# A change to a kernel

A Trainium2 kernel in raw Bass. Each change is traced through the code before it is run; then its result is given, and at the end why.

## The inputs

From the reference program:

~~~python
kernel_name = 'mk_recurrent_d2_jaxref_r8_03f8a8'
~~~

The reference program's inputs, by name, type and shape:

~~~text
L0_attn_x: float32 [8, 512, 128]
L0_attn_Wz: float32 [128, 128]
L0_attn_bz: float32 [128]
L0_attn_Wx: float32 [128, 128]
L0_attn_bx: float32 [128]
L0_attn_WB: float32 [128, 16]
L0_attn_bB: float32 [16]
L0_attn_WC: float32 [128, 16]
L0_attn_bC: float32 [16]
L0_attn_Wdt: float32 [128, 128]
L0_attn_bdt: float32 [128]
L0_attn_A_log: float32 [128, 16]
L0_attn_Wout: float32 [128, 128]
L0_attn_bout: float32 [128]
L0_ffn_router_w: float32 [8, 128]
L0_ffn_w1_w: float32 [8, 512, 128]
L0_ffn_w1_b: float32 [8, 512]
L0_ffn_w2_w: float32 [8, 128, 512]
L0_ffn_w2_b: float32 [8, 128]
L0_ffn_wg_w: float32 [8, 512, 128]
L0_ffn_wg_b: float32 [8, 512]
L1_attn_WQ: float32 [128, 128]
L1_attn_WK: float32 [128, 128]
L1_attn_WV: float32 [128, 128]
L1_ffn_w_ln1: float32 [128]
L1_ffn_Wq: float32 [128, 1024]
L1_ffn_Wkva: float32 [128, 48]
L1_ffn_Wkvb: float32 [16, 512]
L1_ffn_Wo: float32 [1024, 128]
L1_ffn_w_ln2: float32 [128]
L1_ffn_Wgate: float32 [128, 8]
L1_ffn_expert_bias: float32 [8]
L1_ffn_Wg: float32 [8, 128, 64]
L1_ffn_Wu: float32 [8, 128, 64]
L1_ffn_Wd: float32 [8, 64, 128]
L1_ffn_sWg: float32 [1, 128, 64]
L1_ffn_sWu: float32 [1, 128, 64]
L1_ffn_sWd: float32 [1, 64, 128]
~~~

## The kernel

This version passes the check below. Parts that the changes do not touch are left out, as marked.

~~~python
from contextlib import ExitStack
import numpy as np
import concourse.bass as bass
from concourse import mybir
ALU = mybir.AluOpType
ACT = mybir.ActivationFunctionType
AX = mybir.AxisListType.X
F32 = mybir.dt.float32
BF16 = mybir.dt.bfloat16
F32R = mybir.dt.float32r
U32 = mybir.dt.uint32
P = 128
B, L = 8, 512
J = L // P
# ... lines 15 to 21 left out
MT = E * I1 // P
# ... lines 23 to 32 left out
WEIGHTS = [
    ("ident", [P, P]), ("sel_bc", [96, 32]), ("mask", [P, P]), ("mask_t", [P, P]), ("cos", [P, L]), ("sin", [P, L]),
    ("one_row", [P, 1]), ("lower", [P, E * E]), ("sel_den", [P, 4]), ("sel_comb", [3 * E, MT * P]),
# ... lines 36 to 38 left out
    ("before", [P, P]), ("ones", [P, P]), ("steps", [P, T]), ("tiles", [P, NT]),
# ... lines 40 to 42 left out
    ("router1", [P, E]), ("bias1", [P, E]), ("wg1", [P, (MT + 1) * P]), ("wu1", [P, MT * P]), ("wd1", [P, (MT + 1) * P]),
# ... lines 44 to 46 left out
LAYER0_ONLY = {"before", "ones", "steps", "tiles", "router0"}
# ... lines 48 to 50 left out
FIRST = ("ident", "router0")
COUNTS = ("before", "ones", "steps", "tiles")
# ... lines 53 to 70 left out
        bank = [ctx.enter_context(nc.psum_tensor(f"bank{i}", [P, 2, L], F32)) for i in range(4)]
        def bk(i):
            return bank[i // 2][:, i % 2, :]
# ... lines 74 to 121 left out
    def link(ins):
        count[0] += 1
        ins.then_inc(sem, 1)
        eng.wait_ge(sem, count[0])
# ... lines 126 to 142 left out
class Scan:
# ... lines 144 to 175 left out
    def take_dt(self, act, b, at):
        af, v, s, c = self.nc.scalar.activation, self.v, self.s, self.c
# ... lines 178 to 183 left out
        af(v["log_dt"][:], v["log_dt"][:], ACT.Exp, scale=-1.0).then_inc(s["sc_exp"], 1)
# ... lines 185 to 187 left out
    def take_z(self, act, b, at):
# ... lines 189 to 191 left out
        self.nc.scalar.activation(self.v["z"][:], at, ACT.Tanh, bias=self.half_bz[:], scale=0.5).then_inc(self.s["sc_z"], 1)
    def decay(self, act, b, k, landed=None):
# ... lines 194 to 198 left out
        for j in range(PER):
            state = PER * k + j
            last = self.nc.scalar.activation(self.v["a"][:, n % 2, j, 1:L], self.v["dt"][:, 1:L], ACT.Exp,
                                             scale=self.neg_a[:, state:state + 1])
# ... lines 203 to 252 left out
        to = v["ub"] if k >= 1 else v["y"]
# ... lines 254 to 272 left out
def route(nc, sems_of_stage, bk, c, x, xs, t):
# ... lines 274 to 277 left out
    with ExitStack() as own:
# ... lines 279 to 295 left out
        slot = sb("slot", [P, T, E])
# ... lines 297 to 318 left out
        with nc.Block() as block:
            @block.sync
            def _(sp):
# ... lines 322 to 338 left out
                late = 0
                for name, _ in WEIGHTS:
                    if name in ("wg1", "wu1"):
                        sp.dma_start(c[name][:, 0:MT * P], w[name][:, 0:MT * P]).then_inc(t["late_in"], 16)
                        shared = MT * P + (I1 if name == "wg1" else 0)
                        sp.dma_start(c["wg1"][:, shared:shared + I1], w[name][:, MT * P:MT * P + I1]).then_inc(t["late_in"], 16)
                        late += 2
                    elif name in LATE:
                        load(name, t["late_in"])
                        late += 1
# ... lines 349 to 354 left out
                late += 1
# ... lines 356 to 358 left out
                for b in range(SCANNED, B):
                    sp.wait_ge(s["xnt_ready"], b + 1)
                    sp.dma_start(t["xnt_d"][b], xn_t_all[:, b * L:(b + 1) * L]).then_inc(t["late_in"], 16)
                    late += 1
# ... lines 363 to 368 left out
                for table, name, first_half, second_half in tables:
                    for low in (0, 64):
# ... lines 371 to 373 left out
                        late += 3
                for low in (0, 64):
                    for table, name, half in ((t["cos_q"], "cos", even), (t["sin_q"], "sin", odd)):
                        rows = w[name][half, :].unsqueeze(1).to_broadcast([16, 4, L])
                        sp.dma_start(table[low:low + 64, :], rows).then_inc(t["late_in"], 16)
                        late += 1
                sp.wait_ge(s["rows_out"], 16 * B)
                sp.wait_ge(s["rows16_in"], 64)
                sp.wait_ge(t["late_in"], 16 * late)
            @block.tensor
            def _(pe):
                mm = nc.tensor.matmul
                pe.wait_ge(s["first_in"], 16 * len(FIRST))
                for b in range(B + 1):
                    if b < B:
# ... lines 389 to 391 left out
                        for j in range(J):
                            last = nc.tensor.transpose(bk(b % 4)[:, j * P:(j + 1) * P], rows_all[:, b * J + j, :], c["ident"][:])
# ... lines 394 to 407 left out
                nc.tensor.transpose(bk(3)[:, 0:E * XB // P], bias_rows[:, :],
                                    c["ident"][0:E * XB // P, 0:E * XB // P]).then_inc(s["cols_psum"], 1)
                pe.wait_ge(s["others_in"], 16 * len(OTHERS))
                nc.tensor.transpose(bk(2)[:, 0:P], c["wq1"][:], c["ident"][:])
                nc.tensor.transpose(bk(2)[:, P:2 * P], c["wk1"][:], c["ident"][:]).then_inc(s["weights_psum"], 1)
# ... lines 413 to 444 left out
            def _(act):
                af = nc.scalar.activation
                act.wait_ge(s["eps_ready"], 1)
                for b in range(B + 1):
# ... lines 449 to 451 left out
                    if b >= 1:
                        act.wait_ge(s["xnt_psum"], b)
                        af(xn_t_all[:, (b - 1) * L:b * L], bk((b - 1) % 4), ACT.Copy).then_inc(s["xnt_ready"], 1)
# ... lines 455 to 461 left out
                af(counted[:], bk(5)[:, 0:P], ACT.Copy).then_inc(s["counted_ready"], 1)
                af(lane[:], bk(5)[:, P:P + 1], ACT.Copy).then_inc(s["lane_ready"], 1)
                scan.logarithm(act, 0)
                act.wait_ge(s["cols_psum"], 1)
                af(t["bcol"][:], bk(3)[:, 0:E * XB // P], ACT.Copy).then_inc(s["cols_ready"], 1)
                act.wait_ge(s["weights_psum"], 1)
                af(c["wq1"][:], bk(2)[:, 0:P], ACT.Copy, scale=float(P) ** -0.5)
                af(c["wk1"][:], bk(2)[:, P:2 * P], ACT.Copy).then_inc(s["weights_ready"], 1)
                act.wait_ge(s["latent_psum"], 1)
                latent = bk(1)[:, 0:H * LAT].rearrange("p (t pp par f) -> p t par pp f", t=2, pp=4, par=2)
                for tile in range(2):
                    for par in range(2):
                        last = af(wq_kind[:, 2, tile, 64 * par:64 * par + 64].rearrange("p (f pp) -> p pp f", pp=4),
                                  latent[:, tile, par, :, :], ACT.Copy)
                last.then_inc(s["latent_ready"], 1)
                act.wait_ge(s["both_psum"], 1)
                af(wqk1[:], bk(2)[:, 2 * P:3 * P], ACT.Copy).then_inc(s["both_ready"], 1)
# ... lines 479 to 482 left out
                for n in range(4):
                    last = af(wvo[32 * n:32 * n + LAT, :, :], bk(2)[32 * n:32 * n + LAT, :].rearrange("p (g f) -> p g f", g=4), ACT.Copy)
                last.then_inc(s["values_ready"], 1)
                act.wait_ge(s["lane_ready"], 1)
                for part in range(PARTS):
                    lo, hi = part * T // PARTS, (part + 1) * T // PARTS
                    act.wait_ge(s["tile_ready"], part + 1)
                    for i in range(lo, hi):
                        af(named[:, i, :, 0, :], at_tile[:, i, :, :], ACT.Copy, scale=float(i))
                    af(named[:, lo:hi, :, 1, :], at_tile[:, lo:hi, :, :], ACT.Copy, scale=lane[:]).then_inc(s["named_ready"], 1)
            @block.gpsimd
            def _(pool):
# ... lines 495 to 516 left out
                g_.tensor_copy(t["ident16"][:], c["ident"][:])
# ... lines 518 to 631 left out
def experts0(nc, sems_of_stage, bk, c, xs, ys, t):
# ... lines 633 to 635 left out
    with ExitStack() as own:
# ... lines 637 to 661 left out
        with nc.Block() as block:
# ... lines 663 to 687 left out
            def _(pe):
                mm = nc.tensor.matmul
                def turn_rows(w):
# ... lines 691 to 694 left out
                    for i in range(2):
                        last = nc.tensor.transpose(bk(4)[:, i * P:(i + 1) * P], xrow[:, 2 * w + i, :], c["ident"][:])
# ... lines 697 to 759 left out
            def _(act):
                af = nc.scalar.activation
                def take_rows(w):
# ... lines 763 to 765 left out
                    af(xcol[:, w % 3, :], bk(4)[:, 0:ROWS], ACT.Copy).then_inc(s["xcol_ready"], 1)
                def take_outputs(w):
                    act.wait_ge(s["down_psum"], 2 * (w + 1))
                    af(flat(yrow[:, 2 * w:2 * w + 2, :]), bk(5)[:, 0:ROWS], ACT.Copy).then_inc(s["yrow_ready"], 1)
# ... lines 770 to 789 left out
                def late(m):
                    at = chunk_due(m)
                    return m >= 2 and at is not None and at[1] % 2 == 0
# ... lines 793 to 795 left out
                for m in range(NT + 2):
# ... lines 797 to 800 left out
                    if late(m):
# ... lines 802 to 804 left out
                    if not late(m):
# ... lines 806 to 885 left out
WHEN = dict(
    gather=-27, fetch=-23, weigh_first=-23, combine=-22, silu0=-21, end0=-20, roots=-20, norm=-19, turn_xn=-18, scale=-18, turn_xr=-17,
# ... lines 888 to 890 left out
    heads_a=29, heads_b=30, squares=31, roots2=31, scale2=32, turn2=33, router=35, rank=38, gates_a=38, gates_b=39, ups_a=39, ups_b=40,
    turn_gates=41, gate_hidden=44, down_a=46, down_b=47, final=48, result=49)
# ... lines 893 to 907 left out
ROWS_KEPT = 3
DENS, INVERT, SPREAD, TAKE = 7, 8, 8, 11
def layer1(nc, sems_of_stage, bk, bank, c, x, ys, out, t):
# ... lines 911 to 915 left out
    with ExitStack() as own:
# ... lines 917 to 919 left out
        xn = sb("xn", [P, ROWS_KEPT, J, P])
# ... lines 921 to 929 left out
        srow = sb("srow", [P, 2, J, P])
# ... lines 931 to 948 left out
        x2 = sb("x2", [P, J, P])
        hm = sb("hm", [P, MT + 1, L])
# ... lines 951 to 954 left out
        ahead_bc = (x2[:].rearrange("p j d -> p (j d)"), srow[:, 0, :, :].rearrange("p j d -> p (j d)"))
        q1 = work_a
        xm, xm_t, ffn = work_a, work_b, work_a
        def rows_of(tile):
            return tile[:].rearrange("p (j d) -> p j d", j=J)
        names = ("x_in moe0_ready tanh0_ready grow_ready var_ready rstd_ready rrms_ready xn_ready xnt_psum xnt_ready xr_ready xrt_psum xrt_ready "
# ... lines 961 to 963 left out
                 "att_psum x2_ready ssq_ready rrms2_ready xm_ready xmt_psum xmt_ready logits_psum logits_used shifted exp_ready gates_ready "
                 "gates_psum gates_t_ready gates_out gates_in g1_psum silu1_ready u1_psum hm1_ready hm_ready moe_psum moe_ready tanh_ready "
                 "out_ready stored dve_chain pool_chain moe0_parts tanh0_parts grow_parts pick_ready half0_ready shift_ready "
                 "ahead_in ahead_psum ahead_taken ahead_exp ahead_ln ahead_sum ahead_bc_out ahead_x_out ahead_dt_out x_landed dt_landed")
        s = dict(zip(names.split(), sems_of_stage(" ".join("l1_" + n for n in names.split()), own, taken)))
        max_in = sems_of_stage("l1_max_in0 l1_max_in1", own, taken)
        q_in = sems_of_stage("l1_q_in0 l1_q_in1", own, taken)
        rows_gathered = t["rows_gathered"]
        first_rows = sems_of_stage(" ".join(f"l1_first_rows{j}" for j in range(J)), own, taken)
        key_groups = (((0, 0),), ((1, 0), (3, 3 * P)), ((2, 0),))
        KG = len(key_groups)
        query_groups = (((3, 0),), ((2, 0), (0, 3 * P)), ((1, 0),))
        def due(slot, what):
            b, rest = divmod(slot - WHEN[what], SLOTS)
            return b if rest == 0 and 0 <= b < B else None
        def late(slot, what, by=3):
            b = due(slot - by, what)
            return b if b == B - 2 else b if (b := due(slot, what)) != B - 2 else None
        def hidden_at(b, n):
# ... lines 983 to 988 stand in the diff
            m = 2 * b + tile
            if kind < 2:
                eng.wait_ge(s["rope_ready"], 2 * m + kind + 1)
            else:
                eng.wait_ge(s["lat_ready"], m + 1)
            if m >= 3 and kind == 0:
                eng.wait_ge(s["st_psum"], 12 * (m - 2))
            for par in range(2):
                low = 64 * par + 16 * kind
                eng.dma_start(q_all[low:low + 16, m % 3, :, :].bitcast(F32),
                             query_rows_of[tile][64 * par:64 * par + 64, kind, :]).then_inc(q_in[tile], 16)
        def scan_start(b):
            return SCAN_START + SCAN_STRIDE * NC * (b - SCANNED)
        def scan_due(slot, what):
            for b in range(SCANNED, B):
                after, bank_of = SCAN_PIECES[scan_start(b) % SLOTS][what]
                if slot == scan_start(b) + after and not (b >= AHEAD and what in ONLY_FIRST):
                    return b, bank_of
# ... lines 1007 to 1016 left out
        with nc.Block() as block:
            @block.sync
            def _(sp):
                def fetch_x(b):
                    if b >= 3:
                        sp.wait_ge(s["out_ready"], b - 2)
# ... lines 1023 to 1071 left out
                def store(b):
                    sp.wait_ge(s["out_ready"], b + 1)
                    sp.dma_start(out[b].rearrange("(j p) d -> p j d", p=P), rows_of(ffn)).then_inc(s["stored"], 16)
                fetch_x(0)
                for slot in range(SLOT0, SLOT1):
# ... lines 1077 to 1123 left out
                    if (b := late(slot, "result", 8)) is not None:
# ... lines 1125 to 1127 left out
            def _(pe):
                mm = nc.tensor.matmul
                tr = nc.tensor.transpose
                ident = c["ident"]
                held = {}
                def claim(n, taker, count):
                    if n in held:
                        pe.wait_ge(*held[n])
                    held[n] = (taker, count)
                    return bk(n)
# ... lines 1138 to 1141 left out
                def ahead_entries():
                    pe.wait_ge(s["ahead_in"], 16 * (B - AHEAD))
                    pe.wait_ge(scan.s["sc_rows"], SCANNED)
                    to = claim(7, s["ahead_taken"], 1)
# ... lines 1146 to 1221 left out
                def turn_maxima(quad):
                    pe.wait_ge(s["max_used"], 6 * (quad + 1))
                    to = claim(7, s["nmt_ready"], quad + 1)
                    tr(to[0:4 * J, 0:P], neg_max[:, quad % 2, :, :].rearrange("p h i -> p (h i)"), ident[:]).then_inc(s["nmt_psum"], 1)
                def rows_to_t(to, rows, sem):
                    for j in range(J):
                        last = tr(to[:, j * P:(j + 1) * P], rows[:, j, :], ident[:])
                    last.then_inc(s[sem], 1)
                def queries(b, tile):
                    if b == 0:
                        keep_clock(bk(2), 6 if tile == 0 else 8)
                    pe.wait_ge(s["xrt_ready"], b + 1)
                    for kind in range(2):
                        last = mm(claim(5 + kind, s["rope_used"], 2 * b + tile + 1), wq_kind[:, kind, tile, :], xr_t[:],
                                  start=True, stop=True)
                    last.then_inc(s["rope_psum"], 1)
                def latents(b, tile):
                    mm(claim(6 + tile, s["lat_ready"], 2 * b + tile + 1), wq_kind[:, 2, tile, :], xr_t[:],
                       start=True, stop=True).then_inc(s["lat_psum"], 1)
                def gate_part(b, n, to):
                    taken = (s["silu1_ready"], (MT + 1) * b + n + 1) if n < MT else (s["hm1_ready"], hidden_at(b, MT))
                    mm(claim(to, *taken), c["wg1"][:, n * P:(n + 1) * P], xm_t[:],
                       start=True, stop=True).then_inc(s["g1_psum"], 1)
                def up_part(b, n, to):
                    mm(claim(to, s["hm1_ready"], hidden_at(b, n)), c["wu1"][:, n * P:(n + 1) * P], xm_t[:],
                       start=True, stop=True).then_inc(s["u1_psum"], 1)
# ... lines 1248 to 1254 stand in the diff
                              start=(g == 0 and j == 0), stop=(g == 3 and j == J - 1))
                def last_reciprocals():
                    turned_dens = claim(6, s["den_ready"], 1)
                    wide = claim(7, s["yn_ready"], QUADS)
                    rows = o[:, (QUADS - 1) % HEADS_KEPT, :]
                    pe.wait_ge(s["o_ready"], QUADS)
                    for j in range(J):
                        last = mm(turned_dens[:, 4 * j:4 * j + 4], rows[:, j * P:(j + 1) * P], ident[:, LAT:P:32], start=True, stop=True)
                    last.then_inc(s["den_psum"], 1)
                    pe.wait_ge(s["yn_ready"], QUADS - 2)
                    for j in range(J):
                        for g in range(2):
                            heads_part(bk(2), B - 1, g, j)
                    pe.wait_ge(s["den_ready"], 1)
                    for j in range(J):
                        for h in range(4):
                            last = mm(wide[32 * h:32 * h + 32, j * P:(j + 1) * P], prob[:, j, h:h + 1].to_broadcast([P, 32]), ident[:],
                                      start=True, stop=True)
# ... lines 1273 to 1277 left out
                    last.then_inc(s["att_psum"], 1)
                    down_part(B - 2, 2, bk(5))
                    down_part(B - 2, 3, bk(5)).then_inc(s["moe_psum"], 1)
                def last_experts():
# ... lines 1282 to 1286 left out
                    pe.wait_ge(s["x2_ready"], B)
                    up_part(b, 1, 2)
                    pe.wait_ge(s["gates_ready"], B)
                    for j in range(J):
                        last = tr(bk(3)[0:E, j * P:(j + 1) * P], gates[:, j, :], ident[:])
# ... lines 1292 to 1296 left out
                    for n, to in enumerate((4, 1, 0, 2)):
                        mm(claim(to, s["hm_ready"], B + n), pick_two[:, n * P:(n + 1) * P], gates_t, start=True, stop=True).then_inc(s["wide_psum"], 1)
                def last_down():
                    b = B - 1
                    to = claim(5, s["moe_ready"], B)
                    pe.wait_ge(s["hm1_ready"], (MT + 1) * B)
                    for n in (MT, 0, 1, 2, 3):
                        if n < MT:
                            pe.wait_ge(s["hm_ready"], B + n)
                        for j in range(J):
                            last = mm(to[:, j * P:(j + 1) * P], hm[:, n, j * P:(j + 1) * P], c["wd1"][:, n * P:(n + 1) * P],
                                      start=(n == MT and j == 0), stop=(n == MT - 1 and j == J - 1))
                    last.then_inc(s["moe_psum"], 1)
                scan.project_out(pe, SCANNED - 1, bk(2))
                for slot in range(SLOT0, SLOT1):
# ... lines 1312 to 1323 left out
                    if slot == LAST_SLOT + 1:
                        down_part(B - 2, 1, bk(5))
                        last_reciprocals()
                    if (quad := quad_due(slot, 6 - LEAD)) is not None:
                        turn_maxima(quad)
                    if (at := scan_due(slot, "out")) is not None:
                        scan.project_out(pe, at[0], claim(at[1], scan.s["sc_rows"], at[0] + 1))
                    if (at := scan_due(slot, "z")) is not None:
                        if at[0] >= AHEAD:
                            pe.wait_ge(s["xts_in"], 16 * (at[0] - SCANNED + 1))
                        scan.project("z", claim(at[1], scan.s["sc_z"], at[0] + 1), xn_ts[:])
                    if (at := scan_due(slot, "bc")) is not None:
                        pe.wait_ge(s["xts_in"], 16 * (at[0] - SCANNED + 1))
                        scan.project("bc", claim(at[1], scan.s["sc_bc"], at[0] + 1), xn_ts[:])
                    if (at := scan_due(slot, "dt")) is not None:
                        scan.project("dt", claim(at[1], scan.s["sc_dtr"], at[0] + 1), xn_ts[:])
                    if (at := scan_due(slot, "x")) is not None:
                        scan.project("x", claim(at[1], scan.s["sc_u"], at[0] + 1), xn_ts[:])
                    if (b := due(slot, "heads_a")) is not None and b < B - 1:
                        to = claim(5, s["x2_ready"], b + 1)
                        pe.wait_ge(s["yn_ready"], 4 * b + 3)
# ... lines 1345 to 1350 stand in the diff
                            last = heads_part(bk(5), b, 3, j)
                        last.then_inc(s["att_psum"], 1)
                    if slot == WHEN["ahead"]:
                        ahead_entries()
                        ahead_steps(AHEAD, B - 1)
                    if (b := due(slot, "turn_xn")) is not None:
                        to = claim(7, s["xnt_ready"], b + 1)
                        if b == 0:
                            keep_clock(to, 10)
                        pe.wait_ge(s["xn_ready"], b + 1)
                        rows_to_t(to, xn[:, b % ROWS_KEPT, :, :], "xnt_psum")
                        if b == 0:
                            ahead_steps(B - 1, B)
                    if (b := due(slot, "turn_xr")) is not None:
                        pe.wait_ge(s["xr_ready"], b + 1)
                        rows_to_t(claim(6, s["xrt_ready"], b + 1), xr, "xrt_psum")
                    if (b := due(slot, "turn2")) is not None:
                        to = claim(7, s["xmt_ready"], b + 1)
                        if b == B - 1:
# ... lines 1370 to 1372 left out
                    if (b := due(slot, "key")) is not None:
# ... lines 1374 to 1376 left out
                        mm(claim(5, s["k_used"], b + 1), wk_kind[:, 0, :], xr_t[:], start=True, stop=True)
                        mm(claim(6, s["k_used"], b + 1), wk_kind[:, 1, :], xr_t[:], start=True, stop=True).then_inc(s["k_psum"], 1)
                    if (b := due(slot, "router")) is not None:
                        pe.wait_ge(s["xmt_ready"], b + 1)
                        to = claim(7, s["logits_used"], b + 1)
# ... lines 1382 to 1392 left out
                    if (b := due(slot, "values")) is not None:
                        if b == 0:
                            keep_clock(bk(2), 7)
                        to = claim(5, s["vaug_ready"], b + 1)
# ... lines 1397 to 1414 left out
                    if (b := due(slot, "turn_gates")) is not None and b < B - 1:
                        pe.wait_ge(s["gates_ready"], b + 1)
                        to = claim(6, s["gates_t_ready"], b + 1)
                        tr(to[0:J * E, 0:P], gates[:].rearrange("p j e -> p (j e)"), ident[:]).then_inc(s["gates_psum"], 1)
                    if (b := due(slot, "qk1")) is not None:
                        pe.wait_ge(s["xnt_ready"], b + 1)
                        mm(claim(5, s["qk1_ready"], b + 1), t["wqk1"][:], xn_t[:], start=True, stop=True).then_inc(s["qk1_psum"], 1)
                        to = claim(7, s["v1_ready"], b + 1)
# ... lines 1423 to 1425 left out
                    if (b := due(slot, "scores1")) is not None:
                        pe.wait_ge(s["qk1_ready"], b + 1)
                        for g in range(KG):
                            to = claim(5 + g, s["p1_ready"], 3 * b + g + 1)
# ... lines 1430 to 1434 left out
                    if (b := due(slot, "turn1")) is not None:
                        pe.wait_ge(s["p1_ready"], 3 * b + 3)
                        for g in range(KG):
                            to = claim(5 + g, s["pt_ready"], 3 * b + g + 1)
                            for kt, at in key_groups[g]:
                                for i in range(kt, J):
                                    gi, col = {3: (0, 0), 2: (1, 0), 0: (1, 3 * P), 1: (2, 0)}[i]
                                    last = tr(to[:, at + (i - kt) * P:at + (i - kt + 1) * P], p1[:, gi, col + kt * P:col + (kt + 1) * P], ident[:])
                            last.then_inc(s["pt_psum"], 1)
                    if (b := due(slot, "average1")) is not None:
                        pe.wait_ge(s["pt_ready"], 3 * b + 3)
                        pe.wait_ge(s["v1_ready"], b + 1)
                        to = claim(5, s["srow_ready"], b + 1)
                        for i in range(J):
                            for kt in range(i + 1):
                                gk, col = {0: (0, 0), 1: (1, 0), 3: (1, 3 * P), 2: (2, 0)}[kt]
                                last = mm(to[:, i * P:(i + 1) * P], p1_t[:, gk, col + (i - kt) * P:col + (i - kt + 1) * P], v1[:, kt, :],
                                          start=(kt == 0), stop=(kt == i))
                        last.then_inc(s["av1_psum"], 1)
# ... lines 1454 to 1466 stand in the diff
                        pe.wait_ge(s["hm_ready"], B - 1)
                        down_part(B - 2, 0, to)
            @block.scalar
            def _(act):
                af = nc.scalar.activation
                def exponentials(slot):
                    kg = slot % 6 // 2
                    act.wait_ge(s["st_psum"], slot + 1)
                    if slot >= RING:
                        quad, r = divmod(slot - RING, 6)
                        act.wait_ge(s["av_done"], KG * quad + r // 2 + 1)
                    width = sum(L - kt * P for kt, _ in key_groups[kg])
                    af(probs[:, slot % RING, :, 0:width], bank[1][:, :, 0:width], ACT.Exp, scale=0.125).then_inc(s["p_ready"], 1)
                def take_quad(quad):
                    act.wait_ge(s["av_done"], KG * (quad + 1))
                    if quad >= HEADS_KEPT:
                        act.wait_ge(s["att_psum"], (quad - HEADS_KEPT) // 4 + 1)
                    af(o[:, quad % HEADS_KEPT, :], bk(4), ACT.Copy).then_inc(s["o_ready"], 1)
                def take_maxima(quad):
# ... lines 1486 to 1488 left out
                    af(neg_max_t[:, quad % 2, :], bk(7)[0:4 * J, 0:P], ACT.Copy).then_inc(s["nmt_ready"], 1)
                def latents(b, tile):
# ... lines 1491 to 1496 left out
                    af(query_rows_of[tile][:, 2, :], bk(6 + tile), ACT.Copy).then_inc(s["lat_ready"], 1)
                def silus(b, first, last_n, banks):
                    for n, at in zip(range(first, last_n), banks):
                        act.wait_ge(s["g1_psum"], (MT + 1) * b + n + 1)
                        if n == 0 and b == 0:
                            act.wait_ge(s["ahead_dt_out"], 16 * (B - AHEAD))
                        if n == 0 and b >= 1:
                            act.wait_ge(s["moe_psum"], b)
                        if n < MT:
# ... lines 1506 to 1523 left out
                for slot in range(SLOT0, SLOT1):
# ... lines 1525 to 1546 left out
                    if slot == WHEN["combine"]:
                        for j in range(J):
                            act.wait_ge(s["moe0_parts"], j + 1)
                            af(grow0[:, j, :], expert_out[:, 0, j, :], ACT.Tanh, scale=0.5).then_inc(s["tanh0_parts"], 1)
# ... lines 1551 to 1553 left out
                                take_ahead_x(AHEAD, B - 1)
                    if (b := due(slot, "weigh_first")) is not None and b >= 1:
                        act.wait_ge(rows_gathered, 16 * 2 * J * b)
                        for j in range(J):
                            last = af(expert_out[:, 0, j, :], expert_out[:, 0, j, :], ACT.Copy, scale=t["gate2"][:, 0, b * J + j:b * J + j + 1])
                        last.then_inc(s["half0_ready"], 1)
                    if (at := scan_due(slot, "dt")) is not None:
                        scan.take_dt(act, at[0], bk(at[1]))
                    if (at := scan_due(slot, "log")) is not None:
                        scan.logarithm(act, at[0])
                    if (at := chunk_due(slot, -1)) is not None:
                        scan.decay(act, *at, (s["dt_landed"], 16 * (at[0] - SCANNED)) if at[0] >= AHEAD else None)
                    if slot == WHEN["ahead_exp"]:
                        act.wait_ge(s["ahead_taken"], 9)
                        af(ahead_log, ahead_log, ACT.Exp, scale=-1.0).then_inc(s["ahead_exp"], 1)
                    if slot == WHEN["ahead_ln"]:
                        act.wait_ge(s["ahead_exp"], 1)
                        af(ahead_log, ahead_log, ACT.Ln, bias=1.0).then_inc(s["ahead_ln"], 1)
                        nc.scalar.preload_act_table(ACT.Exp)
# ... lines 1573 to 1578 stand in the diff
                        for j in range(J):
                            last = af(work_b[:, j * P:(j + 1) * P], x2_of(b)[:, j, :], ACT.Square, accum_out=ssq[:, j:j + 1])
                        last.then_inc(s["ssq_ready"], 1)
                    if (b := due(slot, "norm")) is not None and b >= 1:
                        act.wait_ge(s["shift_ready"], b)
                        if b >= ROWS_KEPT:
                            act.wait_ge(s["x2_ready"], b - ROWS_KEPT + 1)
                        for j in range(J):
                            last = af(xn[:, b % ROWS_KEPT, j, :], xt[:, b % 3, j, :], ACT.Identity, scale=rstd[:, j:j + 1], bias=shift[:, j:j + 1])
                        last.then_inc(s["xn_ready"], 1)
                    if (b := due(slot, "scale")) is not None and b >= 1:
                        act.wait_ge(s["xn_ready"], b + 1)
                        act.wait_ge(s["rrms_ready"], b + 1)
                        for j in range(J):
                            last = af(xr[:, j, :], xn[:, b % ROWS_KEPT, j, :], ACT.Copy, scale=rrms[:, j:j + 1])
                        last.then_inc(s["xr_ready"], 1)
                    if (b := due(slot, "scale2")) is not None and b < B - 1:
                        act.wait_ge(s["rrms2_ready"], b + 1)
                        if b >= 1:
                            act.wait_ge(s["stored"], 16 * b)
                        for j in range(J):
                            last = af(xm_of(b)[:, j, :], x2_of(b)[:, j, :], ACT.Copy, scale=rrms2[:, j:j + 1])
                        last.then_inc(s["xm_ready"], 1)
                    if (b := due(slot, "turn_xn")) is not None:
                        act.wait_ge(s["xnt_psum"], b + 1)
                        af(xn_t[:], bk(7), ACT.Copy).then_inc(s["xnt_ready"], 1)
# ... lines 1605 to 1607 left out
                    if (b := due(slot, "turn_xr")) is not None:
                        act.wait_ge(s["xrt_psum"], b + 1)
                        af(xr_t[:], bk(6), ACT.Copy, scale=c["ln1"][:]).then_inc(s["xrt_ready"], 1)
                        if b == 0:
                            take_ahead_dt(AHEAD + 1, B)
                    if (b := due(slot, "turn2")) is not None:
                        act.wait_ge(s["xmt_psum"], b + 1)
                        act.wait_ge(s["ssq_ready"], b + 1)
                        af(xm_t[:], bk(7), ACT.Copy, scale=c["ln2"][:]).then_inc(s["xmt_ready"], 1)
                    if (b := due(slot, "key")) is not None:
                        act.wait_ge(s["kk_ready"], b + 1)
                        af(kr[:, b % 2, :], kk[:, b % 2, :], ACT.Copy).then_inc(s["kr_ready"], 1)
# ... lines 1620 to 1625 left out
                    if (b := due(slot, "values")) is not None:
                        act.wait_ge(s["vaug_psum"], b + 1)
                        af(vaug[:, b % 2, :, 0:LAT], bk(5).rearrange("p (j f) -> p j f", j=J)[:, :, 0:LAT], ACT.Copy).then_inc(s["vaug_ready"], 1)
# ... lines 1629 to 1631 left out
                    if due(slot, "gates_a") == B - 1:
                        silus(B - 1, 0, 5, (7, 5, 6, 4, 1))
                        act.wait_ge(s["gates_psum"], B)
                        af(gates_t, bk(3)[0:E, :], ACT.Copy).then_inc(s["gates_t_ready"], 1)
                    elif (b := due(slot, "gates_a")) is not None:
                        silus(b, 0, 3, (7, 5, 6))
                    if (b := due(slot, "gates_b")) is not None and b < B - 1:
                        silus(b, 3, 5, (7, 5))
                    if (b := due(slot, "turn_gates")) is not None and b < B - 1:
                        act.wait_ge(s["gates_psum"], b + 1)
                        if b >= 1:
                            act.wait_ge(s["gates_out"], 16 * b)
                        af(gates_rows, bk(6)[0:J * E, 0:P], ACT.Copy).then_inc(s["gates_t_ready"], 1)
                    if (b := due(slot, "qk1")) is not None:
                        act.wait_ge(s["qk1_psum"], b + 1)
                        af(q1[:], bk(5), ACT.Copy).then_inc(s["qk1_ready"], 1)
                        act.wait_ge(s["v1_psum"], b + 1)
                        af(v1[:].rearrange("p j d -> p (j d)"), bk(7), ACT.Copy).then_inc(s["v1_ready"], 1)
                    if (b := due(slot, "turn1")) is not None:
                        act.wait_ge(q_in[1], 96 * (b + 1))
                        if b >= 2:
                            act.wait_ge(s["hm_ready"], b - 1)
                        for g in range(KG):
                            width = sum(L - kt * P for kt, _ in key_groups[g])
# ... lines 1656 to 1665 stand in the diff
                g_ = nc.gpsimd
                for slot in range(SLOT0, SLOT1):
                    if slot == LAST_SLOT + 1:
                        pool.wait_ge(s["p_ready"], SLOTS * B)
                        g_.tensor_copy(pick_two.rearrange("e (n w) -> e n w", n=E),
                                       c["ident"][32:32 + E, 32:32 + E].unsqueeze(2).to_broadcast([E, E, 64])).then_inc(s["pick_ready"], 1)
                        pool.wait_ge(s["pick_ready"], 1)
                    if slot == SCAN_START - 7:
                        for k in range(2):
                            for what in range(2):
                                scan.load_rows(pool, SCANNED, k, what)
                    for what, ahead in ((0, 7), (1, 5)):
                        if (at := chunk_due(slot, -ahead)) is not None and at > (SCANNED, 1):
                            if at == (SCANNED, 2) and what == 0:
                                pool.wait_ge(q_in[0], 96)
                            scan.load_rows(pool, *at, what, (s["ahead_bc_out"], 16 * (B - AHEAD)) if at[0] >= AHEAD else None)
                    if (b := due(slot, "gather")) is not None:
                        if b == 1:
                            pool.wait_ge(s["grow_parts"], J)
# ... lines 1685 to 1706 left out
            def _(dve):
# ... lines 1708 to 1757 left out
                def add_heads(b, at):
                    dve.wait_ge(s["att_psum"], b + 1)
                    v.tensor_tensor(x2_of(b), xn[:, b % ROWS_KEPT, :, :], bk(at).rearrange("p (j d) -> p j d", j=J), ALU.add).then_inc(s["x2_ready"], 1)
                def hidden(b, n, at):
                    dve.wait_ge(s["silu1_ready"], (MT + 1) * b + n + 1)
                    if n < MT:
                        dve.wait_ge(s["u1_psum"], MT * b + n + 1)
# ... lines 1765 to 1767 left out
                v.memset(hm[I1:P, MT, :], 0.0)
                scan.finish(dve, SCANNED - 1, bk(2))
                for slot in range(SLOT0, SLOT1):
# ... lines 1771 to 1790 left out
                    if slot == LAST_SLOT + 1:
# ... lines 1792 to 1797 left out
                        add_heads(B - 1, 2)
# ... lines 1799 to 1811 left out
                        dve.wait_ge(rows_gathered, 16 * 2 * J * b)
                        dve.wait_ge(s["half0_ready"], b)
                        for j in range(J):
                            last = v.scalar_tensor_tensor(expert_out[:, 0, j, :], expert_out[:, 1, j, :],
                                                          t["gate2"][:, 1, b * J + j:b * J + j + 1],
                                                          expert_out[:, 0, j, :], ALU.mult, ALU.add)
                        last.then_inc(s["moe0_ready"], 1)
                    if (b := due(slot, "end0")) is not None and b >= 1:
                        dve.wait_ge(s["tanh0_ready"], b)
                        v.scalar_tensor_tensor(grow0[:], grow0[:], 1.0, expert_out[:, 0, :, :], ALU.add, ALU.mult).then_inc(s["grow_ready"], 1)
                        dve.wait_ge(s["grow_ready"], b)
                        dve.wait_ge(scan.s["sc_rows"], b + 1)
                        link(v.scalar_tensor_tensor(grow0[:], t["scan"]["rows"][:, b % 3, :, :], 0.5, grow0[:], ALU.mult, ALU.mult))
                        dve.wait_ge(s["x_in"], 16 * (b + 1))
                        link(v.tensor_tensor(xt[:, b % 3, :, :], xt[:, b % 3, :, :], grow0[:], ALU.add))
                        for j in range(J):
                            last = v.bn_stats(stats[:, j, :], xt[:, b % 3, j, :])
                        link(last)
# ... lines 1830 to 1837 stand in the diff
                            v.scalar_tensor_tensor(shift[:], mv[:, :, 0], -1.0, rstd[:], ALU.mult, ALU.mult).then_inc(s["shift_ready"], 1)
                        else:
                            for j in range(J):
                                last = v.tensor_scalar(xn[:, b, j, :], xt[:, b, j, :], mv[:, j, 0:1], rstd[:, j:j + 1],
                                                       ALU.subtract, ALU.mult)
                            last.then_inc(s["xn_ready"], 1)
                    if (b := due(slot, "scale")) == 0:
                        dve.wait_ge(s["xn_ready"], b + 1)
                        dve.wait_ge(s["rrms_ready"], b + 1)
                        v.tensor_tensor(xr[:], xn[:, b % ROWS_KEPT, :, :], rrms[:].unsqueeze(2).to_broadcast([P, J, P]), ALU.mult).then_inc(s["xr_ready"], 1)
                    if (b := due(slot, "scale2")) == B - 1:
                        dve.wait_ge(s["x2_ready"], b + 1)
                        dve.wait_ge(s["rrms2_ready"], b + 1)
                        v.tensor_tensor(xm_of(b), x2_of(b), rrms2[:].unsqueeze(2).to_broadcast([P, J, P]), ALU.mult).then_inc(s["xm_ready"], 1)
                    if (b := due(slot, "key")) is not None:
                        dve.wait_ge(s["k_psum"], b + 1)
                        if b >= 1:
                            dve.wait_ge(s["rope_ready"], 4 * b)
                        v.tensor_tensor(kk[:, b % 2, :], bk(5), cos_k[:], ALU.mult)
# ... lines 1857 to 1878 left out
                    if due(slot, "ups_a") == B - 1:
                        for n, at in ((0, 0), (MT, 1), (1, 2), (2, 7), (3, 5)):
# ... lines 1881 to 1885 left out
                    elif (b := due(slot, "ups_a")) is not None:
                        hidden(b, 0, 6)
                        hidden(b, MT, 5)
# ... lines 1889 to 1897 left out
                        last.then_inc(s["max1_ready"], 1)
                    if (b := due(slot, "gate_hidden")) is not None and b < B - 1:
                        dve.wait_ge(s["gates_in"], 32 * (b + 1))
                        dve.wait_ge(s["hm1_ready"], (MT + 1) * (b + 1))
                        v.tensor_tensor(hm[:, 0:MT, :], hm[:, 0:MT, :], gate_wide[:], ALU.mult).then_inc(s["hm_ready"], 1)
                    if (at := scan_due(slot, "make_dt")) is not None:
                        scan.make_dt(dve, at[0])
                    if slot == WHEN["ahead_add"]:
                        dve.wait_ge(s["ahead_taken"], 9)
                        dve.wait_ge(s["ahead_ln"], 1)
                        v.tensor_tensor(ahead_relu[:, 0:B - AHEAD, :], ahead_relu[:, 0:B - AHEAD, :], ahead_log, ALU.add).then_inc(s["ahead_sum"], 1)
                    if slot == 0:
                        dve.wait_ge(s["ahead_bc_out"], 16 * (B - AHEAD))
                    if (b := landing_due(slot, -2)) is not None:
                        dve.wait_ge(s["x_landed"], 16 * (b - SCANNED))
                        dve.wait_ge(s["dt_landed"], 16 * (b - SCANNED))
                        scan.multiply_landed(dve, b)
                    if (at := scan_due(slot, "x")) is not None:
                        scan.make_u(dve, at[0], bk(at[1]))
# ... lines 1917 to 1928 stand in the diff
                    if (b := due(slot, "average1")) is not None:
                        dve.wait_ge(s["av1_psum"], b + 1)
                        dve.wait_ge(s["rden1_ready"], b + 1)
                        if b >= 2:
                            dve.wait_ge(s["out_ready"], b - 1)
                        v.tensor_tensor(srow[:, b % 2, :, :], bk(5).rearrange("p (j d) -> p j d", j=J),
                                        rden1[:].unsqueeze(2).to_broadcast([P, J, P]), ALU.mult).then_inc(s["srow_ready"], 1)
                    if (quad := quad_due(slot, INVERT)) is not None and quad < QUADS - 1:
                        dve.wait_ge(s["dens_in"], 16 * (quad + 1))
                        if quad >= 1:
                            dve.wait_ge(s["rec_out"], 16 * quad)
                        v.reciprocal(recs[:], dens[:]).then_inc(s["recip_ready"], 1)
                    if (quad := quad_due(slot, TAKE)) is not None and quad < QUADS - 2:
                        take_heads(quad)
        nc.all_engine_barrier(sems_to_clear=span(taken))
def shape_tables():
    rows = np.arange(P)
    lane = rows % 64
    freq = (1.0 / np.float32(100000.0) ** (np.arange(0, ROPE, 2, dtype=np.float32) / np.float32(ROPE))).astype(np.float32)
# ... lines 1948 to 1962 left out
    tile_col = np.arange(MT * P)
    sel_comb = np.arange(3 * E)[:, None] % E == tile_col[None, :] // I1
    tables = {
        "ident": np.eye(P), "sel_bc": sel_bc, "mask": np.where(rows[None, :] > rows[:, None], MASKED, 0.0),
# ... lines 1967 to 1971 left out
def lay_out(i):
# ... lines 1973 to 1991 left out
    down = i["L1_ffn_Wd"].reshape(MT, P, P).transpose(1, 0, 2)
    down_shared = np.concatenate([i["L1_ffn_sWd"][0], np.zeros((P - I1, P), np.float32)])[:, None, :]
    return {
# ... lines 1995 to 2008 left out
        "wd1": np.concatenate([down, down_shared], axis=1).reshape(P, (MT + 1) * P),
# ... lines 2010 to 2030 left out
~~~

## The check

Each version is built for the chip and then run in the instruction-level simulator with its race detector on. The run must end, and the outputs must be finite and agree with the reference within bounds. A version can fail by a data race, a semaphore race, a deadlock, NaN or inf, wrong values, a read of memory that it has not written, or a refusal by the build. The simulator fills memory that was never written with NaN and refuses most reads of bytes that still belong to an earlier tile.

## Change 1, to the kernel above

~~~diff
--- before.py
+++ after.py
@@ -983,6 +983,8 @@
             return (MT + 1) * b + (1, 3, 4, 5, 2)[n]
         def x2_of(b):
             return x2[:] if b < B - 1 else xn[:, b % ROWS_KEPT, :, :]
+        def summed(b):
+            return bk(6).rearrange("p (j d) -> p j d", j=J) if b < B - 2 else x2_of(b)
         def xm_of(b):
             return rows_of(xm) if b < B - 1 else grow0[:]
         def query_rows(eng, b, tile, kind):
@@ -1248,7 +1250,7 @@
                 def down_part(b, j, to):
                     for n in range(MT + 1):
                         last = mm(to[:, j * P:(j + 1) * P], hm[:, n, j * P:(j + 1) * P], c["wd1"][:, n * P:(n + 1) * P],
-                                  start=(n == 0), stop=(n == MT))
+                                  start=(n == 0 and b >= B - 2), stop=(n == MT and (j == J - 1 or b >= B - 2)))
                     return last
                 def heads_part(to, b, g, j):
                     return mm(to[:, j * P:(j + 1) * P], o[:, (4 * b + g) % HEADS_KEPT, j * P:(j + 1) * P], wvo[:, g, :],
@@ -1345,6 +1347,7 @@
                         for j in range(J):
                             for g in range(3):
                                 heads_part(to, b, g, j)
+                        mm(to, ident[:], xn[:, b % ROWS_KEPT, :, :].rearrange("p j d -> p (j d)"), start=False, stop=False)
                     if (b := due(slot, "heads_b")) is not None and b < B - 1:
                         pe.wait_ge(s["yn_ready"], 4 * (b + 1))
                         for j in range(J):
@@ -1454,13 +1457,14 @@
                     if due(slot, "down_a") == B - 1:
                         last_down()
                     elif (b := due(slot, "down_a")) is not None and b != B - 2:
-                        to = claim(5, s["moe_ready"], b + 1)
+                        to = claim(6, s["out_ready"], b + 1)
+                        mm(to, ident[:], x2[:].rearrange("p j d -> p (j d)"), start=True, stop=False)
                         pe.wait_ge(s["hm_ready"], b + 1)
                         for j in range(J // 2):
                             down_part(b, j, to)
                     if (b := due(slot, "down_b")) is not None and b < B - 2:
                         for j in range(J // 2, J):
-                            last = down_part(b, j, bk(5))
+                            last = down_part(b, j, bk(6))
                         last.then_inc(s["moe_psum"], 1)
                     if slot == LAST_SLOT:
                         to = claim(5, s["moe_ready"], B - 1)
@@ -1573,6 +1577,11 @@
                     if (b := due(slot, "silu0")) is not None and b >= 1:
                         act.wait_ge(s["moe0_ready"], b)
                         af(grow0[:], expert_out[:, 0, :, :], ACT.Tanh, scale=0.5).then_inc(s["tanh0_ready"], 1)
+                    if (b := due(slot, "heads_b")) is not None and b < B - 1:
+                        act.wait_ge(s["att_psum"], b + 1)
+                        if b >= 1:
+                            act.wait_ge(s["out_ready"], b)
+                        af(x2[:].rearrange("p j d -> p (j d)"), bk(5), ACT.Copy).then_inc(s["x2_ready"], 1)
                     if slot == LAST_SLOT + 2 or ((b := due(slot, "squares")) is not None and b < B - 1):
                         b = B - 1 if slot == LAST_SLOT + 2 else b
                         act.wait_ge(s["x2_ready"], b + 1)
@@ -1656,10 +1665,13 @@
                             act.wait_ge(s["pt_psum"], 3 * b + g + 1)
                             af(p1_t[:, g, 0:width], bk(5 + g)[:, 0:width], ACT.Copy).then_inc(s["pt_ready"], 1)
                     if (b := late(slot, "final")) is not None:
-                        act.wait_ge(s["moe_ready"], b + 1)
+                        if b < B - 2:
+                            act.wait_ge(s["moe_psum"], b + 1)
+                        else:
+                            act.wait_ge(s["moe_ready"], b + 1)
                         if b == B - 1:
                             act.wait_ge(s["stored"], 16 * b)
-                        af(rows_of(ffn), x2_of(b), ACT.Tanh, scale=0.5).then_inc(s["tanh_ready"], 1)
+                        af(rows_of(ffn), summed(b), ACT.Tanh, scale=0.5).then_inc(s["tanh_ready"], 1)
             @block.gpsimd
             def _(pool):
                 link = chain_of(pool, s["pool_chain"])
@@ -1830,8 +1842,6 @@
                         for j in range(J):
                             last = v.bn_aggr(mv[:, j, :], stats[:, j, :])
                         last.then_inc(s["var_ready"], 1)
-                    if (b := due(slot, "heads_b")) is not None and b < B - 1:
-                        add_heads(b, 5)
                     if (b := due(slot, "norm")) is not None:
                         dve.wait_ge(s["rstd_ready"], b + 1)
                         if b >= 1:
@@ -1917,12 +1927,19 @@
                     if (b := due(slot, "turn1")) is not None:
                         dve.wait_ge(s["p1_ready"], 3 * b + 3)
                         v.reciprocal(rden1[:], den1[:]).then_inc(s["rden1_ready"], 1)
-                    if (b := late(slot, "down_b")) is not None:
+                    if (b := late(slot, "down_b")) is not None and b >= B - 2:
                         dve.wait_ge(s["moe_psum"], b + 1)
                         v.tensor_tensor(x2_of(b), x2_of(b), bk(5).rearrange("p (j d) -> p j d", j=J), ALU.add).then_inc(s["moe_ready"], 1)
                     if (b := late(slot, "result", 8)) is not None:
+                        if b < B - 2:
+                            dve.wait_ge(s["moe_psum"], b + 1)
+                            dve.wait_ge(s["tanh_ready"], b + 1)
+                            v.scalar_tensor_tensor(srow[:, b % 2, :, :], srow[:, b % 2, :, :], 0.5, summed(b),
+                                                   ALU.mult, ALU.mult).then_inc(s["moe_ready"], 1)
+                        else:
+                            dve.wait_ge(s["moe_ready"], b + 1)
+                            link(v.scalar_tensor_tensor(srow[:, b % 2, :, :], srow[:, b % 2, :, :], 0.5, summed(b), ALU.mult, ALU.mult))
                         dve.wait_ge(s["moe_ready"], b + 1)
-                        link(v.scalar_tensor_tensor(srow[:, b % 2, :, :], srow[:, b % 2, :, :], 0.5, x2_of(b), ALU.mult, ALU.mult))
                         dve.wait_ge(s["tanh_ready"], b + 1)
                         link(v.scalar_tensor_tensor(rows_of(ffn), rows_of(ffn), 1.0, srow[:, b % 2, :, :], ALU.add, ALU.mult))
                         v.tensor_tensor(rows_of(ffn), rows_of(ffn), xt[:, b % 3, :, :], ALU.add).then_inc(s["out_ready"], 1)
~~~

### Trace

1. The hunks, in order.
- `summed(b)` is new: bank 6 viewed as `[P, J, P]` for b < 6, otherwise `x2_of(b)` (B = 8).
- `down_part`: for b < 6 no matmul has `start`; `stop` is set only on the last n of j = 3.
- heads_a: an identity matmul adds `xn` into bank 5.
- down_a and down_b for b < 6 move from bank 5 to bank 6, opened by an identity matmul of `x2`, and claimed until `out_ready` b+1.
- ACT, heads_b: copies bank 5 to `x2` and increments `x2_ready`.
- ACT, final: waits `moe_psum` for b < 6 and reads `summed(b)`.
- DVE: `add_heads(b, 5)` is removed from the loop.
- DVE: the `down_b` add stays only for b >= 6; the result block reads bank 6 for b < 6 and increments `moe_ready` there.

2. Heads accumulation. `heads_part` has `start=(g == 0 and j == 0)`, which clears the bits of bank 5. The first write of each j then overwrites and later ones add. When the new matmul runs, g = 0..2 has written all 512 columns, so `start=False` adds `ident.T @ xn = xn`. The last g = 3, j = 3 keeps `stop`. The output is 512 fp32, one bank. `xn` and `ident` already meet on PE in `rows_to_t`, so the operand types agree. The sum is the same residual that `add_heads` formed.

3. Is `xn` ready and kept? PE waits `xn_ready` b+1 in turn_xn at 24b-18, before heads_a at 24b+29. The overwrite of the slot is by norm for b+3, which waits `x2_ready` b+1. That increment follows `att_psum` b+1, which a later PE matmul carries, and the Trainium skill's TensorE page has matmuls completing in program order. The slot is safe.

4. The ACT copy. It waits `att_psum` b+1, and bank 5 is claimed with `claim(5, s["x2_ready"], b + 1)`, so no later claim enters before the copy ends. Could `x2` still be in use? Its readers for b-1 are squares and scale2 on ACT, and the new PE matmul. For b >= 1 the copy waits `out_ready` b; that follows `moe_psum` b, hence the PE read, and through the hidden chain the ACT reads. For b = 6 it waits `out_ready` 6, the result of b = 5. Closed by `act.wait_ge(s["out_ready"], b)`.

5. For b = 0 the copy lacks that wait, and `x2` also serves as `ahead_bc`. The DVE wait on `ahead_bc_out` at slot 0 used to stand before its own write at slot 30. Now the path is: that DVE wait, `take_heads` later on DVE, `yn_ready` 4, PE heads_b, `att_psum` 1, ACT. The body of `take_heads` is left out, but PE visibly waits `yn_ready` before heads_b, and quad 3 is taken at slot 18 + 11 = 29, after slot 0. The order holds transitively.

6. `x2_ready` now has two incrementing engines: ACT for b = 0..6, DVE for b = 7 in `add_heads(B - 1, 2)`. Can the DVE increment satisfy a wait for 7 meant for ACT? DVE's routing work for b = 6 (`rank` at 38 + 144 = 182) depends on logits from `xm`, which depends on `rrms2`, `ssq` and `x2_ready` 7. That is before the final DVE block just past the last slot. The ACT increment therefore precedes the DVE one by dependency, although the rank lines themselves are left out.

7. Waits lost with the DVE block: `att_psum` b+1. It ordered the `xn` and `x2` accesses that DVE no longer makes. `norm` on DVE is only b = 0. The overwrite of `o` is guarded by ACT's own `att_psum` wait in `take_quad`. Nothing printed still leans on it.

8. Down accumulation, b = 0. Slot 46: claim bank 6, identity matmul of `x2` with `start=True` over 512 columns sets every bit; then j = 0, 1 for n = 0..MT add. Slot 47: j = 2, 3 add, and `moe_psum` rises to 1. A middle trip, b = 3, does the same at 118 and 119; the last, b = 5, at 166 and 167. For b = 6, 7 the old starts remain: `down_part` with b = 6 keeps `start` at n = 0 per column block, and `last_down` has its own flags. A single `stop` on the last block matches the form `last_down` uses. PE knows `x2` is written: `xmt_ready` b+1, waited at the router, derives from `x2_ready`.

9. Bank 6 readers. ACT tanh at 48 waits `moe_psum`; DVE at 49 waits `moe_psum` and `tanh_ready` b+1, so the two reads do not overlap, which the bank collision rule requires. The next claim waits `out_ready` b+1, after the DVE read. The DVE operation has one PSUM input and one SBUF input, which is legal.

10. Counts. `moe_ready`: the result block gives 1..6 for b = 0..5; the add gives 7 at slot 47 + 3 + 144 = 194 and 8 at 215. Result for b = 6 is at 49 + 8 + 144 = 201, after 194. All are on DVE and monotone. After the new increment, `dve.wait_ge(s["moe_ready"], b + 1)` orders the `srow` read that follows. `moe_psum` still gets one increment per b, and `silus` waits `moe_psum` b before overwriting `hm`.

11. Does ACT writing tanh into `ffn` earlier hurt? `work_a` also holds `xm` and `q1`. `xm` of b was transposed by PE before `moe_psum`, and the store of b-1 was awaited at scale2 through `stored` 16b. No reader is exposed in the printed lines.

12. Can bank 6 deadlock? A `claim(6)` after down_a at 46 and before down_b at 47 would wait `out_ready` that down_b must enable. Modulo 24 the hold is slots 22 to 25. Known claims of 6 include turn_xr at 7, turn_gates at 17, gates_a and ups_a near 14 to 15. Slots of key, queries, latents, scores1, turn1 and the scan pieces are left out, so this stays undetermined; no printed line shows a clash.

13. ACT waiting at slot 30 for `att_psum`: ACT already waited at 31 for `x2_ready` derived from it, and `out_ready` b arises on DVE at 24b+1. For b = 1 that is slot 25 against the copy at 54. No cycle shows.

14. Weighing. No printed fault was found. The riskiest new access is the pair of ACT and DVE reads of bank 6, closed by `dve.wait_ge(s["tanh_ready"], b + 1)` and the `out_ready` claim. The residual risk is a deadlock over bank 6 from unseen slots, then a race in the ahead buffers. The forecast is a pass.

Verdict before the run: it passes the check (chance of passing: 79 in 100).

### Result

The version passed the check. It also gave the right result on a Trainium2 chip.

## Why change 1 passed

A near version failed with a data race:

~~~text
PsumBankConflict: PSUM bank conflict (core 0): DVE READ(bank3) and the earlier Activation READ(bank3) both use PSUM bank 6, partitions 0-31, and nothing orders them: the earlier instruction is Activation instruction #586 and engine DVE is only synchronized with Activation instructions through #584.
Prior Instruction I-11971 : ACT Activation wait:S[l1_moe_psum]>=1 out=[dt.float32@work_a_set:[[512, 128], [1, 512]]] in=[dt.float32@bank3_set:[[1024, 128], [1, 512]], 0, 0.5, 0] func=ActivationFunctionType.Tanh  update:S[l1_tanh_ready]++1
[cut]
~~~

From that version to this one:

~~~diff
--- before.py
+++ after.py
@@ -1934,4 +1934,5 @@
                         if b < B - 2:
                             dve.wait_ge(s["moe_psum"], b + 1)
+                            dve.wait_ge(s["tanh_ready"], b + 1)
                             v.scalar_tensor_tensor(srow[:, b % 2, :, :], srow[:, b % 2, :, :], 0.5, summed(b),
                                                    ALU.mult, ALU.mult).then_inc(s["moe_ready"], 1)
~~~

The place most easily broken is PSUM bank 6 after the down projection. For b < B - 2, `summed(b)` is `bk(6)`. ACT reads it in `af(rows_of(ffn), summed(b), ACT.Tanh, scale=0.5)` and DVE reads it in the result block. Both wait for PE through `moe_psum`, but that wait does not order the two readers.

The line that does is `dve.wait_ge(s["tanh_ready"], b + 1)`, placed before DVE's `scalar_tensor_tensor`. The near version lacked exactly that line. Its message names a DVE READ and the Activation Tanh READ (I-11971, which updates `l1_tanh_ready`) on bank 6, with DVE synchronized only through Activation #584 while the Tanh is #586. The later common `tanh_ready` wait came too late there, after DVE had already read the bank.

The rule comes from the message and from the Trainium skill's PSUM page, which agree: two engines may not touch one bank and quadrant at once, reads against reads included. That page measured the collision error and wrong read data on trn2; no chip run of the near version is shown.

PE is kept out by `claim(6, s["out_ready"], b + 1)`, since `out_ready` follows DVE's read. In the kernel before the change, both engines took `x2_of(b)` from SBUF, so no bank was shared there.

The trace in hindsight. Step 9 decided it: it named the ACT and DVE reads and the `tanh_ready` wait between them.

Step 13 is false in "`out_ready` b arises on DVE at 24b+1" and "slot 25". That count comes from the result of b-1, at 49 + 24(b-1) = 24b + 25, so 49 for b = 1. It still precedes 54.

Step 7 is false in "`norm` on DVE is only b = 0": the block runs for every b, and from b = 1 on it writes `shift`; only its `xn` write is confined to b = 0.

Steps 5 and 6 rested on left-out bodies (`take_heads`, rank), and step 12 on left-out slots. Step 11 left `q1` unproved in `work_a`. The pass settles the doubts about deadlock over bank 6 and the ahead buffers for the check, and the chip run gave the right result.

To carry over. When a change makes a second engine read a PSUM bank directly, check that the two readers are ordered with each other, not only each with the matmul, because reads of one bank and quadrant by two engines collide too.
